# A change to a kernel

A Trainium2 kernel in raw Bass. Each change is traced through the code before it is run; then its result is given, and at the end why.

## The inputs

From the reference program:

~~~python
kernel_name = 'mk_seq_preln_d1_jaxref_r8_96ab4f'
~~~

The reference program's inputs, by name, type and shape:

~~~text
L0_attn_x: float32 [1, 2048, 128]
L0_attn_Wq: float32 [128, 128]
L0_attn_bq: float32 [128]
L0_attn_Wk: float32 [128, 128]
L0_attn_bk: float32 [128]
L0_attn_Wv: float32 [128, 128]
L0_attn_bv: float32 [128]
L0_attn_Wo: float32 [128, 128]
L0_attn_bo: float32 [128]
L0_ffn_w_gate: float32 [352, 128]
L0_ffn_w_up: float32 [352, 128]
L0_ffn_w_down: float32 [128, 352]
~~~

## The kernel

This version passes the check below. Parts that the changes do not touch are left out, as marked.

~~~python
import concourse.bass as bass
from concourse import mybir
from contextlib import ExitStack
def preln_attention_fp4_ffn_kernel(nc, x, Wq, bq, Wk, bk, Wv, bv, Wo, bo, w_gate, w_up, w_down, out):
    fp32, fp16 = mybir.dt.float32, mybir.dt.float16
    ALU, ACT, AX = mybir.AluOpType, mybir.ActivationFunctionType, mybir.AxisListType
    P = 128
    S, D = x.shape[1], x.shape[2]
    NT = S // P
    INNER = w_gate.shape[0]
    BLOCK = 16
    WROWS = 88
    WT = INNER // WROWS
    QC = D + INNER
    HALF = S // 2
    BANK = 512
    EPS = 1e-5
    LAST = 8
    SHRINK = 1.0 - 2.0 ** -22
    MAGIC = 2.0 ** 22
    FLOOR = 1.25
    x_rows = x[0, :, :].rearrange("(p i) d -> p i d", i=NT)
    out_rows = out[0, :, :].rearrange("(p i) d -> p i d", i=NT)
    ctx = ExitStack()
    with ctx:
        def sb(name, shape, dt=fp32):
            return ctx.enter_context(nc.sbuf_tensor(name, shape, dt))
        def sem(name):
            return ctx.enter_context(nc.semaphore(name))
        x_sb = sb("x_sb", [P, NT, D])
        xbo = sb("xbo", [P, NT, D])
# ... lines 32 to 34 left out
        ident = sb("ident", [P, P])
# ... lines 36 to 49 left out
        vo = sb("vo", [P, NT, D])
        wgu_in = sb("wgu_in", [WROWS, 2 * WT, D])
        wd_in = sb("wd_in", [P, INNER])
        wgu_q = sb("wgu_q", [WROWS, 2 * WT, D])
        wgu_a = sb("wgu_a", [WROWS, 2 * WT, D])
        wd_q = sb("wd_q", [P, INNER])
        wd_a = sb("wd_a", [P, INNER])
        wgu_s = sb("wgu_s", [WROWS, 4, 2 * WT * D // BLOCK])
        wd_s = sb("wd_s", [P, 4, INNER // BLOCK])
        wguT = sb("wguT", [P, 2, INNER])
        wdT = sb("wdT", [P, 3, P])
# ... lines 61 to 67 left out
        den = sb("den", [P, 2])
        rden = sb("rden", [P, 2])
# ... lines 70 to 77 left out
        qsrc = sb("qsrc", [P, QC])
        qsc = sb("qsc", [P, 4, QC // BLOCK])
        qv = sb("qv", [P, QC])
        qa = sb("qa", [P, QC])
        qdst = sb("qdst", [P, 2, BANK])
        ffT = sb("ffT", [P, 2, BANK])
        tg = sb("tg", [P, 2, INNER])
        ga = sb("ga", [P, INNER])
        ps = ctx.enter_context(nc.psum_tensor("ps", [P, 8, BANK], fp32))
        flat = ps[:, :, :].rearrange("p b n -> p (b n)")
        scores = [flat[:, 0:HALF], flat[:, HALF:S]]
        RING = 4
        ps_pv, ps_dn = ps[:, 6, 0:D], ps[:, 7, 0:D]
        ps_gate, ps_up = ps[:, 2, 0:INNER], ps[:, 3, 0:INNER]
# ... lines 92 to 98 left out
        s_zero = sem("s_zero")
# ... lines 100 to 106 left out
        s_job = sem("s_job")
        s_up_hi = sem("s_up_hi")
        s_up_lo = sem("s_up_lo")
        s_wq = sem("s_wq")
        s_qk = sem("s_qk")
        s_tanh = sem("s_tanh")
        s_relu = sem("s_relu")
# ... lines 114 to 116 left out
        s_exp = sem("s_exp")
        s_pt = sem("s_pt")
        s_ptc = sem("s_ptc")
        s_pv = sem("s_pv")
        s_x2 = sem("s_x2")
        s_keep = sem("s_keep")
        s_rden = sem("s_rden")
        s_c = sem("s_c")
        s_ve = sem("s_ve")
        s_rs = sem("s_rs")
        s_q = sem("s_q")
        s_v = sem("s_v")
        s_abs = sem("s_abs")
        s_wabs = sem("s_wabs")
        s_xhq = sem("s_xhq")
        s_ft = sem("s_ft")
        s_fc = sem("s_fc")
        s_gate = sem("s_gate")
        s_up = sem("s_up")
        s_tg = sem("s_tg")
        s_ga = sem("s_ga")
        s_h = sem("s_h")
        s_dn = sem("s_dn")
        s_y = sem("s_y")
        block = ctx.enter_context(nc.Block())
        def wait(eng, s, v):
            if not (isinstance(v, int) and v <= 0):
                eng.wait_ge(s, v)
        def tile(t, i):
            return t[:, bass.ds(i, 1), :].rearrange("p a n -> p (a n)")
        def over(t):
            return t.rearrange("p (b a) -> p b a", a=1).broadcast_to([t.shape[0], t.shape[1], BLOCK])
        def blocks(t):
            return t.rearrange("p (b e) -> p b e", e=BLOCK)
        def quant_cols(live, back=0):
            return slice(0 if live(4 + back) else D, QC if live(6 + back) else D)
        def slots(eng, body):
            first, pairs = LAST, (NT - LAST) // 2
            for j in range(first):
                body(j, j % 2, lambda off, j=j: 0 <= j - off < NT)
            with eng.Fori(first, first + 2 * pairs - 1, 2) as j:
                body(j, 0, lambda off: True)
                body(j + 1, 1, lambda off: True)
            for j in range(first + 2 * pairs, NT + LAST):
                body(j, j % 2, lambda off, j=j: 0 <= j - off < NT)
        JOBS = [("x", 0, 4, -1), ("w", 0, 5, -1), ("x", 1, 6, -1), ("k", 0, 7, -1), ("q", 0, 0, -1), ("k", 1, 1, -1),
                ("x", 2, 2, -1),
                ("x", 3, 3, 0), ("k", 2, 4, 0), ("k", 3, 5, 0), ("v", 0, 6, 0), ("v", 1, 7, 0), ("v", 2, 4, 0), ("v", 3, 5, 0),
                ("vo", 0, 6, 1), ("vo", 1, 7, 1), ("vo", 2, 4, 1), ("vo", 3, 5, 1),
                ("q", 1, 6, 2), ("q", 2, 7, 2), ("q", 3, 7, 3), ("gate", 0, 7, 4), ("up", 0, 7, 5), ("down", 0, 7, 6)]
        WITH_REMAINDER = ("x", "w", "k", "q")
        PROJECTIONS = ("k", "q", "v")
        def jobs_of(slot):
            return [n for n, job in enumerate(JOBS) if job[3] == slot]
        def job_at(kind, g):
            return [job[:2] for job in JOBS].index((kind, g))
        def remainders(n):
            return sum(job[0] in WITH_REMAINDER for job in JOBS[:n + 1])
        def wait_out(eng, n):
            eng.wait_ge(s_up_hi, n + 1)
            if JOBS[n][0] in WITH_REMAINDER:
                eng.wait_ge(s_up_lo, remainders(n))
        @block.sync
        def _(sp):
            for c in range(4):
                sp.dma_start(x_sb[:, 4 * c:4 * c + 4, :], x_rows[:, 4 * c:4 * c + 4, :]).then_inc(s_xin[c], 16)
            for n, b in enumerate((bk, bq, bv)):
                sp.dma_start(bias_col[:, n:n + 1], b.rearrange("(p a) -> p a", a=1)).then_inc(s_bias, 16)
            sp.dma_start(bo_rows[:, :], bo.rearrange("(a n) -> a n", a=1).broadcast_to([P, D])).then_inc(s_bo, 16)
            for a, w in enumerate((w_gate, w_up)):
                sp.dma_start(wgu_in[:, WT * a:WT * a + WT, :],
                             w.rearrange("(t p) k -> p t k", p=WROWS)).then_inc(s_wgu, 16)
            sp.dma_start(wd_in[:, :], w_down).then_inc(s_wd, 16)
            def body(j, par, live):
                if live(8):
                    sp.wait_ge(s_y, j - 7)
                    sp.dma_start(tile(out_rows, j - 8), tile(xbo, j - 8)).then_inc(s_store, 16)
            slots(sp, body)
            sp.wait_ge(s_store, 16 * NT)
        @block.gpsimd
        def _(pool):
            nc.gpsimd.memset(ident[:, :], 0.0).then_inc(s_zero, 1)
            pool.wait_ge(s_zero, 1)
            nc.gpsimd.affine_select(out=ident[:, :], in_=ident[:, :], compare_op=ALU.not_equal, fill=1.0,
                                    base=0, pattern=[[-1, P]], channel_multiplier=1).then_inc(s_ident, 1)
            nc.gpsimd.memset(minus_half[:, :], -0.5)
            nc.gpsimd.memset(qdst[:, :, QC:BANK], 0.0).then_inc(s_zero, 1)
            pool.wait_ge(s_zero, 2)
            for c in range(4):
                pool.wait_ge(s_ln1, 9 * (c + 1))
                nc.gpsimd.tensor_tensor(rstd1[:, 4 * c:4 * c + 4], mv1[:, 4 * c:4 * c + 4, 1],
                                        minus_half[:, 0:4], ALU.pow).then_inc(s_rstd1, 1)
            pool.wait_ge(s_bo, 16)
            for i in range(NT):
                if i % 4 == 0:
                    pool.wait_ge(s_xin[i // 4], 16)
                nc.gpsimd.tensor_tensor(xbo[:, i, :], x_sb[:, i, :], bo_rows[:, :], ALU.add).then_inc(s_xbo, 1)
            def theta_half(j, par, h):
                pool.wait_ge(s_u, 2 * j + h + 1)
                cols = slice(h * HALF, (h + 1) * HALF)
                nc.gpsimd.tensor_tensor(theta[:, par, cols], rl[:, par, cols], th1[:, par, cols],
                                        ALU.add).then_inc(s_theta, 1)
            def body(j, par, live):
                if live(5) or live(7):
                    wait(pool, s_ft, j - 6)
                    pool.wait_ge(s_q, 6 * (j - 4))
                    c = quant_cols(live, 1)
                    nc.gpsimd.tensor_tensor(blocks(qdst[:, par ^ 1, c]), blocks(qv[:, c]),
                                            over(qsc[:, 1, c.start // BLOCK:c.stop // BLOCK]), ALU.mult).then_inc(s_xhq, 1)
                if live(4):
                    pool.wait_ge(s_ve, j - 3)
                    wait(pool, s_c, 3 * (j - 4))
                    nc.gpsimd.tensor_tensor(rs2[:, :], ve2[:, :], minus_half[:, 0:1], ALU.pow).then_inc(s_rs, 1)
                if live(1):
                    wait(pool, s_exp, j - 2)
                    theta_half(j - 1, par ^ 1, 1)
                if live(4) or live(6):
                    pool.wait_ge(s_q, 6 * (j - 4) + 4)
                    c = quant_cols(live)
                    nc.gpsimd.tensor_tensor(blocks(qv[:, c]), blocks(qsrc[:, c]),
                                            over(qsc[:, 3, c.start // BLOCK:c.stop // BLOCK]), ALU.mult).then_inc(s_v, 1)
                if live(0):
                    wait(pool, s_exp, j - 1)
                    theta_half(j, par, 0)
            slots(pool, body)
        @block.scalar
        def _(act):
            for n, w in enumerate((Wk, Wq, Wv, Wo)):
                act.dma_start(w_in[:, n, :], w).then_inc(s_w, 16)
            act.wait_ge(s_ident, 1)
            nc.scalar.activation(den[:, 0:1], ident[:, 0:1], ACT.Exp)
            def copy_out(n):
                act.wait_ge(s_job, n + 1)
                kind, g, b, _ = JOBS[n]
                bank = ps[:, b, :]
                cols = slice(g * BANK, (g + 1) * BANK)
                if kind == "w":
                    nc.scalar.copy(wT_hi[:, :, :], bank[:, 0:3 * D].rearrange("p (w n) -> p w n", w=3))
                    ins = nc.scalar.copy(woT[:, :], bank[:, 3 * D:4 * D])
                elif kind == "x":
                    ins = nc.scalar.copy(xnT_hi[:, cols], bank)
                elif kind in PROJECTIONS:
                    if n == job_at("k", 0):
                        act.wait_ge(s_bias, 48)
                    a = PROJECTIONS.index(kind)
                    ins = nc.scalar.activation((kT_hi, qT_hi, vT)[a][:, cols], bank, ACT.Identity,
                                               bias=bias_col[:, a:a + 1])
                elif kind == "vo":
                    ins = nc.scalar.copy(vo[:, 4 * g:4 * g + 4, :], bank.rearrange("p (i n) -> p i n", i=4))
                elif kind == "down":
                    nc.scalar.copy(wdT[:, 0:2, :], bank[:, 0:2 * P].rearrange("p (t n) -> p t n", t=2))
                    ins = nc.scalar.copy(wdT[0:INNER - 2 * P, 2, :], bank[0:INNER - 2 * P, 2 * P:3 * P])
                else:
                    ins = nc.scalar.copy(wguT[:, ("gate", "up").index(kind), :], bank[:, 0:INNER])
                ins.then_inc(s_up_hi, 1)
# ... lines 272 to 284 left out
            def tanhs(i, buf, h):
                cols = slice(h * HALF, (h + 1) * HALF)
                act.wait_ge(s_qk, 2 * i + h + 1)
                wait(act, s_theta, 2 * (i - 2) + h + 1)
                nc.scalar.activation(th1[:, buf, cols], scores[h], ACT.Tanh, scale=0.5)
                nc.scalar.activation(th2[:, buf, cols], scores[h], ACT.Tanh).then_inc(s_tanh, 1)
            def evacuate(j, par, g):
                act.wait_ge(s_pt, 4 * (j - 2) + g + 1)
                if g == 0:
                    wait(act, s_pv, j - 3)
                bank = RING + (par + g + (g > 1)) % 2
                nc.scalar.copy(probT[:, par, g * BANK:(g + 1) * BANK], ps[:, bank, :]).then_inc(s_ptc, 1)
            def body(j, par, live):
                if live(1):
                    tanhs(j - 1, par ^ 1, 1)
                if live(0):
                    tanhs(j, par, 0)
                if isinstance(j, int):
                    if j == 3:
                        act.wait_ge(s_wq, 5)
                        nc.scalar.activation(wgu_a[:, :, :], wgu_q[:, :, :], ACT.Abs, scale=MAGIC).then_inc(s_wabs, 1)
                    if j == 5:
                        act.wait_ge(s_wq, 13)
                        nc.scalar.activation(wd_a[:, :], wd_q[:, :], ACT.Abs, scale=MAGIC).then_inc(s_wabs, 1)
                    for n in jobs_of(j):
                        copy_out(n)
                if isinstance(j, int) and j == 3:
                    act.wait_ge(s_up_hi, job_at("v", 3) + 1)
                    act.wait_ge(s_job, job_at("vo", 3) + 1)
                if live(2):
                    act.wait_ge(s_theta, 2 * (j - 1))
                    act.wait_ge(s_nb, j - 1)
                    wait(act, s_pt, 4 * (j - 3))
                    wait(act, s_rden, j - 3)
                    nc.scalar.activation(prob[:, par, :], theta[:, par, :], ACT.Exp, scale=0.1,
                                         bias=nbias[:, par:par + 1], accum_out=den[:, par:par + 1]).then_inc(s_exp, 1)
                if live(6):
                    act.wait_ge(s_gate, j - 5)
                    wait(act, s_ga, j - 7)
                    nc.scalar.activation(tg[:, par, :], ps_gate, ACT.Tanh, scale=0.5).then_inc(s_tg, 1)
                if live(2):
                    evacuate(j, par, 0)
                    evacuate(j, par, 1)
                if live(5) or live(7):
                    act.wait_ge(s_ft, j - 4)
                    bank = ps[:, RING + par, :]
                    lo, hi = (0 if live(5) else D), (BANK if live(7) else D)
                    nc.scalar.copy(ffT[:, par, lo:hi], bank[:, lo:hi]).then_inc(s_fc, 1)
                if live(2):
                    evacuate(j, par, 2)
                    evacuate(j, par, 3)
                if live(4) or live(6):
                    act.wait_ge(s_v, j - 3)
                    cols = quant_cols(live)
                    nc.scalar.activation(qa[:, cols], qv[:, cols], ACT.Abs, scale=MAGIC).then_inc(s_abs, 1)
            slots(act, body)
        @block.vector
        def _(dve):
            def block_scales(src, sc, steps, base):
                amax, scale, shrunk, inv = (sc[:, n, :] for n in range(4))
                nc.vector.tensor_reduce(amax, blocks(src), AX.X, ALU.max, apply_absolute_value=True).then_inc(steps, 1)
                yield
                dve.wait_ge(steps, base + 1)
                nc.vector.tensor_scalar(shrunk, amax, 1.0 / (6.0 * SHRINK), 1e-12 / SHRINK,
                                        ALU.mult, ALU.max).then_inc(steps, 1)
                nc.vector.tensor_scalar(scale, amax, 1.0 / 6.0, 1e-12, ALU.mult, ALU.max).then_inc(steps, 1)
                yield
                dve.wait_ge(steps, base + 2)
                nc.vector.reciprocal(inv, shrunk).then_inc(steps, 1)
                yield
            def round_fp4(v, a, steps, base, magnitudes, count):
                dve.wait_ge(magnitudes, count)
                nc.vector.scalar_tensor_tensor(out=v, in0=a, scalar=FLOOR * MAGIC, in1=v,
                                               op0=ALU.max, op1=ALU.add).then_inc(steps, 1)
                yield
                dve.wait_ge(steps, base + 1)
                nc.vector.scalar_tensor_tensor(out=v, in0=a, scalar=FLOOR * MAGIC, in1=v,
                                               op0=ALU.max, op1=ALU.subtract, reverse1=True).then_inc(steps, 1)
                yield
# ... lines 364 to 378 left out
            def shift(c):
                dve.wait_ge(s_rstd1, c + 1)
                nc.vector.scalar_tensor_tensor(out=nmr[:, 4 * c - 8:4 * c - 4], in0=mv1[:, 4 * c:4 * c + 4, 0], scalar=-1.0,
                                               in1=rstd1[:, 4 * c:4 * c + 4], op0=ALU.mult, op1=ALU.mult).then_inc(s_nmr, 1)
            def remainder(n):
                dve.wait_ge(s_up_hi, n + 1)
                kind, g, b, _ = JOBS[n]
                bank = ps[:, b, :]
                cols = slice(g * BANK, (g + 1) * BANK)
                if kind == "w":
                    ins = nc.vector.tensor_tensor(wT_lo[:, :, :], bank[:, 0:3 * D].rearrange("p (w n) -> p w n", w=3),
                                                  wT_hi[:, :, :], ALU.subtract)
                elif kind == "x":
                    ins = nc.vector.tensor_tensor(xnT_lo[:, cols], bank, xnT_hi[:, cols], ALU.subtract)
                else:
                    a = PROJECTIONS.index(kind)
                    hi, lo = ((kT_hi, kT_lo), (qT_hi, qT_lo))[a]
                    ins = nc.vector.scalar_tensor_tensor(out=lo[:, cols], in0=bank, scalar=bias_col[:, a:a + 1],
                                                         in1=hi[:, cols], op0=ALU.add, op1=ALU.subtract)
                ins.then_inc(s_up_lo, 1)
# ... lines 399 to 412 left out
            def rows(t):
                return t[:, :, :].rearrange("p t k -> p (t k)")
            def weights():
                dve.wait_ge(s_wgu, 32)
                dve.wait_ge(s_wd, 16)
                for src, sc, v, a, base, count in ((rows(wgu_in), wgu_s, rows(wgu_q), rows(wgu_a), 0, 1),
                                                   (wd_in[:, :], wd_s, wd_q[:, :], wd_a[:, :], 8, 2)):
                    yield from block_scales(src, sc, s_wq, base)
                    dve.wait_ge(s_wq, base + 4)
                    nc.vector.tensor_tensor(blocks(v), blocks(src), over(sc[:, 3, :]), ALU.mult).then_inc(s_wq, 1)
                    yield
                    yield from round_fp4(v, a, s_wq, base + 5, s_wabs, count)
                    dve.wait_ge(s_wq, base + 7)
                    nc.vector.tensor_tensor(blocks(v), blocks(v), over(sc[:, 1, :]), ALU.mult).then_inc(s_wq, 1)
                    yield
            weight_steps = weights()
            WEIGHT_STEPS = {2: 4, 3: 3, 4: 4, 5: 3}
            def relu(i, buf, h):
                cols = slice(h * HALF, (h + 1) * HALF)
                dve.wait_ge(s_tanh, 2 * i + h + 1)
                wait(dve, s_theta, 2 * (i - 2) + h + 1)
                if h == 0:
                    wait(dve, s_nb, i - 1)
                nc.vector.tensor_scalar(rl[:, buf, cols], scores[h], 0.0, None, ALU.max, ALU.max,
                                        accum_out=rmax[:, buf, h:h + 1]).then_inc(s_relu, 1)
            def tanh_sum(i, buf, h):
                cols = slice(h * HALF, (h + 1) * HALF)
                dve.wait_ge(s_tanh, 2 * i + h + 1)
                nc.vector.scalar_tensor_tensor(out=th1[:, buf, cols], in0=th2[:, buf, cols], scalar=1.5,
                                               in1=th1[:, buf, cols], op0=ALU.mult, op1=ALU.add).then_inc(s_u, 1)
# ... lines 443 to 466 left out
            def stage_d(i, par):
                dve.wait_ge(s_tg, i + 1)
                nc.vector.scalar_tensor_tensor(out=ga[:, :], in0=tg[:, par, :], scalar=1.0, in1=ps_gate,
                                               op0=ALU.add, op1=ALU.mult).then_inc(s_ga, 1)
                yield
                dve.wait_ge(s_ga, i + 1)
                dve.wait_ge(s_up, i + 1)
                nc.vector.scalar_tensor_tensor(out=qsrc[:, D:QC], in0=ga[:, :], scalar=0.5, in1=ps_up,
                                               op0=ALU.mult, op1=ALU.mult).then_inc(s_h, 1)
                yield
            def body(j, par, live):
                def layernorm():
                    if live(4):
                        yield from stage_c(j - 4, par)
                def quantization():
                    if live(4):
                        dve.wait_ge(s_c, 3 * (j - 3))
                    if live(6):
                        dve.wait_ge(s_h, j - 5)
                    if live(4) or live(6):
                        wait(dve, s_xhq, j - 4)
                        c = quant_cols(live)
                        yield from block_scales(qsrc[:, c], qsc[:, :, c.start // BLOCK:c.stop // BLOCK],
                                                s_q, 6 * (j - 4))
                def rounding():
                    if live(5) or live(7):
                        c = quant_cols(live, 1)
                        yield from round_fp4(qv[:, c], qa[:, c], s_q, 6 * (j - 5) + 4, s_abs, j - 4)
                ln, quant, fp4 = layernorm(), quantization(), rounding()
                hidden = stage_d(j - 6, par) if live(6) else iter(())
                def advance(steps, count):
                    for _ in range(count):
                        next(steps, None)
                advance(ln, 1)
                advance(fp4, 1)
                advance(ln, 2)
# ... lines 503 to 506 left out
                if live(1):
                    dve.wait_ge(s_relu, 2 * j)
                    wait(dve, s_exp, j - 2)
                    nc.vector.tensor_scalar(nbias[:, par ^ 1:(par ^ 1) + 1], rmax[:, par ^ 1, 0:1],
                                            rmax[:, par ^ 1, 1:2], -0.1, ALU.max, ALU.mult).then_inc(s_nb, 1)
                advance(ln, 1)
                if live(1):
                    tanh_sum(j - 1, par ^ 1, 1)
                if live(0):
                    relu(j, par, 0)
                if isinstance(j, int):
                    for n in jobs_of(j):
                        if JOBS[n][0] in WITH_REMAINDER:
                            remainder(n)
                    for _ in range(WEIGHT_STEPS.get(j, 0)):
                        next(weight_steps, None)
                advance(hidden, 1)
                advance(ln, 1)
                advance(hidden, 1)
                if live(3):
                    dve.wait_ge(s_exp, j - 2)
                    nc.vector.reciprocal(rden[:, par ^ 1:(par ^ 1) + 1],
                                         den[:, par ^ 1:(par ^ 1) + 1]).then_inc(s_rden, 1)
                advance(quant, 2)
                if live(8):
                    dve.wait_ge(s_dn, j - 7)
                    dve.wait_ge(s_keep, j - 7)
                    nc.vector.tensor_tensor(tile(xbo, j - 8), ps_dn, tile(xbo, j - 8), ALU.add).then_inc(s_y, 1)
                advance(quant, 1)
                if live(0):
                    tanh_sum(j, par, 0)
            slots(dve, body)
        @block.tensor
        def _(pe):
            def job(n):
                kind, g, b, _ = JOBS[n]
                for m in range(n - 1, -1, -1):
# ... lines 544 to 573 left out
                else:
                    pe.wait_ge(s_wq, 8)
                    a = ("gate", "up").index(kind)
                    for t in range(WT):
                        ins = nc.tensor.transpose(bank[:, t * WROWS:(t + 1) * WROWS], wgu_q[:, a * WT + t, :],
                                                  ident[0:WROWS, 0:WROWS])
                ins.then_inc(s_job, 1)
            NEEDED = {0: ("k", 1), 1: ("k", 3), 2: ("vo", 3), 3: ("q", 1), 4: ("q", 3), 5: ("gate", 0), 6: ("up", 0),
                      7: ("down", 0)}
            pe.wait_ge(s_ident, 1)
            for n in jobs_of(-1):
                job(n)
            def scores_half(i, h):
                wait(pe, s_tanh, 2 * (i - 1) + h + 1)
                wait(pe, s_relu, 2 * (i - 1) + h + 1)
                if h == 1:
                    wait(pe, s_h, i - 5)
                cols = bass.ts(i, P)
                for q, k, first, last in ((qT_hi, kT_hi, True, False), (qT_hi, kT_lo, False, False),
                                          (qT_lo, kT_hi, False, True)):
                    for b in range(HALF // BANK):
                        c = slice(b * BANK, (b + 1) * BANK)
                        kc = slice(h * HALF + b * BANK, h * HALF + (b + 1) * BANK)
                        ins = nc.tensor.matmul(scores[h][:, c], q[:, cols], k[:, kc], start=first, stop=last)
                ins.then_inc(s_qk, 1)
            def transposes(j, par, g):
                bank = RING + (par + g + (g > 1)) % 2
                for t in range(4 * g, 4 * g + 4):
                    ins = nc.tensor.transpose(ps[:, bank, (t % 4) * P:(t % 4 + 1) * P],
                                              prob[:, par, t * P:(t + 1) * P], ident[:, :])
                ins.then_inc(s_pt, 1)
            def values(j, par, first, count):
                if first == 0:
                    wait(pe, s_x2, j - 3)
                    pe.wait_ge(s_ptc, 4 * (j - 2))
                for t in range(first, first + count):
                    ins = nc.tensor.matmul(ps_pv, probT[:, par ^ 1, t * P:(t + 1) * P], vo[:, t, :],
                                           start=t == 0, stop=t == NT - 1)
                if first + count == NT:
                    ins.then_inc(s_pv, 1)
            def body(j, par, live):
                if isinstance(j, int) and j in NEEDED:
                    n = job_at(*NEEDED[j])
                    pe.wait_ge(s_up_hi, n + 1)
                    pe.wait_ge(s_up_lo, remainders(n))
                if live(1):
                    scores_half(j - 1, 1)
                if live(0):
                    scores_half(j, 0)
                if isinstance(j, int):
                    for n in jobs_of(j):
                        job(n)
                if live(3):
                    values(j, par, 0, 12)
                if live(6) or live(8):
                    pe.wait_ge(s_fc, j - 5)
                if live(6):
                    wait(pe, s_h, j - 6)
                    pe.wait_ge(s_relu, 2 * j if live(1) else 2 * NT)
                    nc.tensor.matmul(ps_gate, ffT[:, par ^ 1, 0:D], wguT[:, 0, :],
                                     start=True, stop=True).then_inc(s_gate, 1)
                    nc.tensor.matmul(ps_up, ffT[:, par ^ 1, 0:D], wguT[:, 1, :], start=True, stop=True).then_inc(s_up, 1)
                if live(8):
                    if isinstance(j, int):
                        wait(pe, s_y, j - 8)
                    for t in range(3):
                        m = min(P, INNER - t * P)
                        ins = nc.tensor.matmul(ps_dn, ffT[0:m, par ^ 1, D + t * P:D + (t + 1) * P], wdT[0:m, t, :],
                                               start=t == 0, stop=t == 2)
                    ins.then_inc(s_dn, 1)
                ffn = live(5) or live(7)
                if live(2):
                    pe.wait_ge(s_exp, j - 1)
                    wait(pe, s_ptc, 4 * (j - 3) + 3)
                    transposes(j, par, 0)
                    wait(pe, s_ptc, 4 * (j - 3) + 4)
                    transposes(j, par, 1)
                if live(3):
                    values(j, par, 12, 2)
                if ffn:
                    if live(2):
                        pe.wait_ge(s_ptc, 4 * (j - 2) + 1)
                    else:
                        pe.wait_ge(s_ptc, 4 * NT)
                        pe.wait_ge(s_fc, j - 5)
                    bank = RING + par
                    pe.wait_ge(s_xhq, j - 4)
                    if isinstance(j, int):
                        pe.wait_ge(s_zero, 2)
                    for t in range(0 if live(5) else 1, 4 if live(7) else 1):
                        ins = nc.tensor.transpose(ps[:, bank, t * P:(t + 1) * P], qdst[:, par ^ 1, t * P:(t + 1) * P],
                                                  ident[:, :])
                    ins.then_inc(s_ft, 1)
                if live(3):
                    values(j, par, 14, 1)
                if live(2):
                    pe.wait_ge(s_ptc, 4 * (j - 2) + 2)
                    transposes(j, par, 2)
                if live(3):
                    values(j, par, 15, 1)
                if live(2):
                    if ffn:
                        pe.wait_ge(s_fc, j - 4)
                    else:
                        pe.wait_ge(s_ptc, 4 * (j - 2) + 1)
                    transposes(j, par, 3)
            slots(pe, body)
_INS = ['L0_attn_x', 'L0_attn_Wq', 'L0_attn_bq', 'L0_attn_Wk', 'L0_attn_bk', 'L0_attn_Wv', 'L0_attn_bv',
        'L0_attn_Wo', 'L0_attn_bo', 'L0_ffn_w_gate', 'L0_ffn_w_up', 'L0_ffn_w_down']
_OUTS = [((1, 2048, 128), 'float32')]
def kernel(**inputs):
# ... lines 685 to 690 left out
    for name in _INS:
        a = _np.ascontiguousarray(inputs[name])
        arrays[f"in_{name}_dram"] = a
        args.append(nc.dram_tensor(f"in_{name}_dram", a.shape, _mybir.dt.from_np(a.dtype), kind="ExternalInput").ap())
    for i, (shape, dtype) in enumerate(_OUTS):
        dt = _mybir.dt.from_np(_np.dtype(dtype))
        args.append(nc.dram_tensor(f"out_{i}_dram", shape, dt, kind="ExternalOutput").ap())
# ... lines 698 to 702 left out
~~~

## The check

Each version is built for the chip and then run in the instruction-level simulator with its race detector on. The run must end, and the outputs must be finite and agree with the reference within bounds. A version can fail by a data race, a semaphore race, a deadlock, NaN or inf, wrong values, a read of memory that it has not written, or a refusal by the build. The simulator fills memory that was never written with NaN and refuses most reads of bytes that still belong to an earlier tile.

## Change 1, to the kernel above

~~~diff
--- before.py
+++ after.py
@@ -150,7 +150,7 @@
             return t.rearrange("p (b e) -> p b e", e=BLOCK)
         def quant_cols(live, back=0):
             return slice(0 if live(4 + back) else D, QC if live(6 + back) else D)
-        def slots(eng, body):
+        def slots(eng, body, tail):
             first, pairs = LAST, (NT - LAST) // 2
             for j in range(first):
                 body(j, j % 2, lambda off, j=j: 0 <= j - off < NT)
@@ -158,16 +158,21 @@
                 body(j, 0, lambda off: True)
                 body(j + 1, 1, lambda off: True)
             for j in range(first + 2 * pairs, NT + LAST):
-                body(j, j % 2, lambda off, j=j: 0 <= j - off < NT)
+                (body if j <= NT else tail)(j, j % 2, lambda off, j=j: 0 <= j - off < NT)
+        def ring_bank(j, par, g):
+            if isinstance(j, int) and j > NT:
+                return (0, 1, RING, RING + 1)[g]
+            return RING + (par + g + (g > 1)) % 2
         JOBS = [("x", 0, 4, -1), ("w", 0, 5, -1), ("x", 1, 6, -1), ("k", 0, 7, -1), ("q", 0, 0, -1), ("k", 1, 1, -1),
                 ("x", 2, 2, -1),
-                ("x", 3, 3, 0), ("k", 2, 4, 0), ("k", 3, 5, 0), ("v", 0, 6, 0), ("v", 1, 7, 0), ("v", 2, 4, 0), ("v", 3, 5, 0),
-                ("vo", 0, 6, 1), ("vo", 1, 7, 1), ("vo", 2, 4, 1), ("vo", 3, 5, 1),
-                ("q", 1, 6, 2), ("q", 2, 7, 2), ("q", 3, 7, 3), ("gate", 0, 7, 4), ("up", 0, 7, 5), ("down", 0, 7, 6)]
+                ("x", 3, 3, 0), ("k", 2, 4, 0), ("k", 3, 5, 0),
+                ("v", 0, 6, 1), ("v", 1, 7, 1), ("v", 2, 4, 1), ("v", 3, 5, 1),
+                ("vo", 0, 6, 2), ("vo", 1, 7, 2), ("vo", 2, 4, 2), ("vo", 3, 5, 2),
+                ("q", 1, 7, 2), ("q", 2, 7, 3), ("q", 3, 7, 4), ("gate", 0, 7, 5), ("up", 0, 7, 6), ("down", 0, 7, 7)]
         WITH_REMAINDER = ("x", "w", "k", "q")
         PROJECTIONS = ("k", "q", "v")
-        def jobs_of(slot):
-            return [n for n, job in enumerate(JOBS) if job[3] == slot]
+        def jobs_of(slot, late=False):
+            return [n for n, job in enumerate(JOBS) if job[3] == slot and (job[0] == "q" and slot >= 0) == late]
         def job_at(kind, g):
             return [job[:2] for job in JOBS].index((kind, g))
         def remainders(n):
@@ -191,7 +196,7 @@
                 if live(8):
                     sp.wait_ge(s_y, j - 7)
                     sp.dma_start(tile(out_rows, j - 8), tile(xbo, j - 8)).then_inc(s_store, 16)
-            slots(sp, body)
+            slots(sp, body, body)
             sp.wait_ge(s_store, 16 * NT)
         @block.gpsimd
         def _(pool):
@@ -216,29 +221,39 @@
                 cols = slice(h * HALF, (h + 1) * HALF)
                 nc.gpsimd.tensor_tensor(theta[:, par, cols], rl[:, par, cols], th1[:, par, cols],
                                         ALU.add).then_inc(s_theta, 1)
-            def body(j, par, live):
+            def fp4_rows(j, par, live):
                 if live(5) or live(7):
                     wait(pool, s_ft, j - 6)
                     pool.wait_ge(s_q, 6 * (j - 4))
                     c = quant_cols(live, 1)
                     nc.gpsimd.tensor_tensor(blocks(qdst[:, par ^ 1, c]), blocks(qv[:, c]),
                                             over(qsc[:, 1, c.start // BLOCK:c.stop // BLOCK]), ALU.mult).then_inc(s_xhq, 1)
+            def inverse_deviation(j, live):
                 if live(4):
                     pool.wait_ge(s_ve, j - 3)
                     wait(pool, s_c, 3 * (j - 4))
                     nc.gpsimd.tensor_tensor(rs2[:, :], ve2[:, :], minus_half[:, 0:1], ALU.pow).then_inc(s_rs, 1)
-                if live(1):
-                    wait(pool, s_exp, j - 2)
-                    theta_half(j - 1, par ^ 1, 1)
+            def scaled_rows(j, live):
                 if live(4) or live(6):
                     pool.wait_ge(s_q, 6 * (j - 4) + 4)
                     c = quant_cols(live)
                     nc.gpsimd.tensor_tensor(blocks(qv[:, c]), blocks(qsrc[:, c]),
                                             over(qsc[:, 3, c.start // BLOCK:c.stop // BLOCK]), ALU.mult).then_inc(s_v, 1)
+            def body(j, par, live):
+                fp4_rows(j, par, live)
+                inverse_deviation(j, live)
+                if live(1):
+                    wait(pool, s_exp, j - 2)
+                    theta_half(j - 1, par ^ 1, 1)
+                scaled_rows(j, live)
                 if live(0):
                     wait(pool, s_exp, j - 1)
                     theta_half(j, par, 0)
-            slots(pool, body)
+            def tail(j, par, live):
+                inverse_deviation(j, live)
+                fp4_rows(j, par, live)
+                scaled_rows(j, live)
+            slots(pool, body, tail)
         @block.scalar
         def _(act):
             for n, w in enumerate((Wk, Wq, Wv, Wo)):
@@ -292,25 +307,14 @@
                 act.wait_ge(s_pt, 4 * (j - 2) + g + 1)
                 if g == 0:
                     wait(act, s_pv, j - 3)
-                bank = RING + (par + g + (g > 1)) % 2
+                bank = ring_bank(j, par, g)
                 nc.scalar.copy(probT[:, par, g * BANK:(g + 1) * BANK], ps[:, bank, :]).then_inc(s_ptc, 1)
-            def body(j, par, live):
-                if live(1):
-                    tanhs(j - 1, par ^ 1, 1)
-                if live(0):
-                    tanhs(j, par, 0)
-                if isinstance(j, int):
-                    if j == 3:
-                        act.wait_ge(s_wq, 5)
-                        nc.scalar.activation(wgu_a[:, :, :], wgu_q[:, :, :], ACT.Abs, scale=MAGIC).then_inc(s_wabs, 1)
-                    if j == 5:
-                        act.wait_ge(s_wq, 13)
-                        nc.scalar.activation(wd_a[:, :], wd_q[:, :], ACT.Abs, scale=MAGIC).then_inc(s_wabs, 1)
-                    for n in jobs_of(j):
-                        copy_out(n)
-                if isinstance(j, int) and j == 3:
-                    act.wait_ge(s_up_hi, job_at("v", 3) + 1)
-                    act.wait_ge(s_job, job_at("vo", 3) + 1)
+            def half_tanh(j, par, live):
+                if live(6):
+                    act.wait_ge(s_gate, j - 5)
+                    wait(act, s_ga, j - 7)
+                    nc.scalar.activation(tg[:, par, :], ps_gate, ACT.Tanh, scale=0.5).then_inc(s_tg, 1)
+            def probabilities(j, par, live):
                 if live(2):
                     act.wait_ge(s_theta, 2 * (j - 1))
                     act.wait_ge(s_nb, j - 1)
@@ -318,26 +322,60 @@
                     wait(act, s_rden, j - 3)
                     nc.scalar.activation(prob[:, par, :], theta[:, par, :], ACT.Exp, scale=0.1,
                                          bias=nbias[:, par:par + 1], accum_out=den[:, par:par + 1]).then_inc(s_exp, 1)
-                if live(6):
-                    act.wait_ge(s_gate, j - 5)
-                    wait(act, s_ga, j - 7)
-                    nc.scalar.activation(tg[:, par, :], ps_gate, ACT.Tanh, scale=0.5).then_inc(s_tg, 1)
-                if live(2):
-                    evacuate(j, par, 0)
-                    evacuate(j, par, 1)
+            def evacuate_ffn(j, par, live):
                 if live(5) or live(7):
                     act.wait_ge(s_ft, j - 4)
                     bank = ps[:, RING + par, :]
                     lo, hi = (0 if live(5) else D), (BANK if live(7) else D)
                     nc.scalar.copy(ffT[:, par, lo:hi], bank[:, lo:hi]).then_inc(s_fc, 1)
-                if live(2):
-                    evacuate(j, par, 2)
-                    evacuate(j, par, 3)
+            def magnitudes(j, live):
                 if live(4) or live(6):
                     act.wait_ge(s_v, j - 3)
                     cols = quant_cols(live)
                     nc.scalar.activation(qa[:, cols], qv[:, cols], ACT.Abs, scale=MAGIC).then_inc(s_abs, 1)
-            slots(act, body)
+            def body(j, par, live):
+                if isinstance(j, int) and j == 0:
+                    for n in jobs_of(j):
+                        copy_out(n)
+                if live(1):
+                    tanhs(j - 1, par ^ 1, 1)
+                if live(0):
+                    tanhs(j, par, 0)
+                if isinstance(j, int):
+                    if j == 4:
+                        act.wait_ge(s_wq, 5)
+                        nc.scalar.activation(wgu_a[:, :, :], wgu_q[:, :, :], ACT.Abs, scale=MAGIC).then_inc(s_wabs, 1)
+                    if j == 6:
+                        act.wait_ge(s_wq, 13)
+                        nc.scalar.activation(wd_a[:, :], wd_q[:, :], ACT.Abs, scale=MAGIC).then_inc(s_wabs, 1)
+                    if j > 0:
+                        for n in jobs_of(j):
+                            copy_out(n)
+                if isinstance(j, int) and j == 3:
+                    act.wait_ge(s_up_hi, job_at("v", 3) + 1)
+                    act.wait_ge(s_job, job_at("vo", 3) + 1)
+                probabilities(j, par, live)
+                if isinstance(j, int):
+                    for n in jobs_of(j, late=True):
+                        copy_out(n)
+                half_tanh(j, par, live)
+                if live(2):
+                    evacuate(j, par, 0)
+                    evacuate(j, par, 1)
+                evacuate_ffn(j, par, live)
+                if live(2):
+                    evacuate(j, par, 2)
+                    evacuate(j, par, 3)
+                magnitudes(j, live)
+            def tail(j, par, live):
+                half_tanh(j, par, live)
+                probabilities(j, par, live)
+                if live(2):
+                    for g in range(4):
+                        evacuate(j, par, g)
+                evacuate_ffn(j, par, live)
+                magnitudes(j, live)
+            slots(act, body, tail)
         @block.vector
         def _(dve):
             def block_scales(src, sc, steps, base):
@@ -426,7 +464,7 @@
                     nc.vector.tensor_tensor(blocks(v), blocks(v), over(sc[:, 1, :]), ALU.mult).then_inc(s_wq, 1)
                     yield
             weight_steps = weights()
-            WEIGHT_STEPS = {2: 4, 3: 3, 4: 4, 5: 3}
+            WEIGHT_STEPS = {2: 2, 3: 2, 4: 3, 5: 4, 6: 3}
             def relu(i, buf, h):
                 cols = slice(h * HALF, (h + 1) * HALF)
                 dve.wait_ge(s_tanh, 2 * i + h + 1)
@@ -474,29 +512,47 @@
                 nc.vector.scalar_tensor_tensor(out=qsrc[:, D:QC], in0=ga[:, :], scalar=0.5, in1=ps_up,
                                                op0=ALU.mult, op1=ALU.mult).then_inc(s_h, 1)
                 yield
+            def layernorm(j, par, live):
+                if live(4):
+                    yield from stage_c(j - 4, par)
+            def quantization(j, live):
+                if live(4):
+                    dve.wait_ge(s_c, 3 * (j - 3))
+                if live(6):
+                    dve.wait_ge(s_h, j - 5)
+                if live(4) or live(6):
+                    wait(dve, s_xhq, j - 4)
+                    c = quant_cols(live)
+                    yield from block_scales(qsrc[:, c], qsc[:, :, c.start // BLOCK:c.stop // BLOCK], s_q, 6 * (j - 4))
+            def rounding(j, live):
+                if live(5) or live(7):
+                    c = quant_cols(live, 1)
+                    yield from round_fp4(qv[:, c], qa[:, c], s_q, 6 * (j - 5) + 4, s_abs, j - 4)
+            def hidden_layer(j, par, live):
+                if live(6):
+                    yield from stage_d(j - 6, par)
+            def inverse_denominators(j, par, live):
+                if live(3):
+                    dve.wait_ge(s_exp, j - 2)
+                    nc.vector.reciprocal(rden[:, par ^ 1:(par ^ 1) + 1],
+                                         den[:, par ^ 1:(par ^ 1) + 1]).then_inc(s_rden, 1)
+            def result(j, live):
+                if live(8):
+                    dve.wait_ge(s_dn, j - 7)
+                    dve.wait_ge(s_keep, j - 7)
+                    nc.vector.tensor_tensor(tile(xbo, j - 8), ps_dn, tile(xbo, j - 8), ALU.add).then_inc(s_y, 1)
+            def advance(steps, count):
+                for _ in range(count):
+                    next(steps, None)
+            def remainders_of(j, late=False):
+                if isinstance(j, int):
+                    for n in jobs_of(j, late):
+                        if JOBS[n][0] in WITH_REMAINDER:
+                            remainder(n)
             def body(j, par, live):
-                def layernorm():
-                    if live(4):
-                        yield from stage_c(j - 4, par)
-                def quantization():
-                    if live(4):
-                        dve.wait_ge(s_c, 3 * (j - 3))
-                    if live(6):
-                        dve.wait_ge(s_h, j - 5)
-                    if live(4) or live(6):
-                        wait(dve, s_xhq, j - 4)
-                        c = quant_cols(live)
-                        yield from block_scales(qsrc[:, c], qsc[:, :, c.start // BLOCK:c.stop // BLOCK],
-                                                s_q, 6 * (j - 4))
-                def rounding():
-                    if live(5) or live(7):
-                        c = quant_cols(live, 1)
-                        yield from round_fp4(qv[:, c], qa[:, c], s_q, 6 * (j - 5) + 4, s_abs, j - 4)
-                ln, quant, fp4 = layernorm(), quantization(), rounding()
-                hidden = stage_d(j - 6, par) if live(6) else iter(())
-                def advance(steps, count):
-                    for _ in range(count):
-                        next(steps, None)
+                ln, quant, fp4 = layernorm(j, par, live), quantization(j, live), rounding(j, live)
+                hidden = hidden_layer(j, par, live)
+                remainders_of(j)
                 advance(ln, 1)
                 advance(fp4, 1)
                 advance(ln, 2)
@@ -514,28 +570,30 @@
                     tanh_sum(j - 1, par ^ 1, 1)
                 if live(0):
                     relu(j, par, 0)
-                if isinstance(j, int):
-                    for n in jobs_of(j):
-                        if JOBS[n][0] in WITH_REMAINDER:
-                            remainder(n)
-                    for _ in range(WEIGHT_STEPS.get(j, 0)):
-                        next(weight_steps, None)
                 advance(hidden, 1)
                 advance(ln, 1)
                 advance(hidden, 1)
-                if live(3):
-                    dve.wait_ge(s_exp, j - 2)
-                    nc.vector.reciprocal(rden[:, par ^ 1:(par ^ 1) + 1],
-                                         den[:, par ^ 1:(par ^ 1) + 1]).then_inc(s_rden, 1)
+                inverse_denominators(j, par, live)
                 advance(quant, 2)
-                if live(8):
-                    dve.wait_ge(s_dn, j - 7)
-                    dve.wait_ge(s_keep, j - 7)
-                    nc.vector.tensor_tensor(tile(xbo, j - 8), ps_dn, tile(xbo, j - 8), ALU.add).then_inc(s_y, 1)
+                result(j, live)
                 advance(quant, 1)
                 if live(0):
                     tanh_sum(j, par, 0)
-            slots(dve, body)
+                remainders_of(j, late=True)
+                if isinstance(j, int):
+                    advance(weight_steps, WEIGHT_STEPS.get(j, 0))
+            def tail(j, par, live):
+                ln, quant, fp4 = layernorm(j, par, live), quantization(j, live), rounding(j, live)
+                hidden = hidden_layer(j, par, live)
+                inverse_denominators(j, par, live)
+                advance(ln, 5)
+                advance(fp4, 2)
+                advance(ln, 1)
+                advance(hidden, 2)
+                advance(quant, 2)
+                result(j, live)
+                advance(quant, 1)
+            slots(dve, body, tail)
         @block.tensor
         def _(pe):
             def job(n):
@@ -578,8 +636,10 @@
                         ins = nc.tensor.transpose(bank[:, t * WROWS:(t + 1) * WROWS], wgu_q[:, a * WT + t, :],
                                                   ident[0:WROWS, 0:WROWS])
                 ins.then_inc(s_job, 1)
-            NEEDED = {0: ("k", 1), 1: ("k", 3), 2: ("vo", 3), 3: ("q", 1), 4: ("q", 3), 5: ("gate", 0), 6: ("up", 0),
-                      7: ("down", 0)}
+            def wait_jobs(kind, g):
+                n = job_at(kind, g)
+                pe.wait_ge(s_up_hi, n + 1)
+                pe.wait_ge(s_up_lo, remainders(n))
             pe.wait_ge(s_ident, 1)
             for n in jobs_of(-1):
                 job(n)
@@ -597,7 +657,7 @@
                         ins = nc.tensor.matmul(scores[h][:, c], q[:, cols], k[:, kc], start=first, stop=last)
                 ins.then_inc(s_qk, 1)
             def transposes(j, par, g):
-                bank = RING + (par + g + (g > 1)) % 2
+                bank = ring_bank(j, par, g)
                 for t in range(4 * g, 4 * g + 4):
                     ins = nc.tensor.transpose(ps[:, bank, (t % 4) * P:(t % 4 + 1) * P],
                                               prob[:, par, t * P:(t + 1) * P], ident[:, :])
@@ -611,11 +671,40 @@
                                            start=t == 0, stop=t == NT - 1)
                 if first + count == NT:
                     ins.then_inc(s_pv, 1)
+            def gate_up(j, par, live):
+                if live(6):
+                    pe.wait_ge(s_fc, j - 5)
+                    wait(pe, s_h, j - 6)
+                    pe.wait_ge(s_relu, 2 * j if live(1) else 2 * NT)
+                    nc.tensor.matmul(ps_gate, ffT[:, par ^ 1, 0:D], wguT[:, 0, :],
+                                     start=True, stop=True).then_inc(s_gate, 1)
+                    nc.tensor.matmul(ps_up, ffT[:, par ^ 1, 0:D], wguT[:, 1, :], start=True, stop=True).then_inc(s_up, 1)
+            def down(j, par, live):
+                if live(8):
+                    pe.wait_ge(s_fc, j - 5)
+                    if isinstance(j, int):
+                        wait(pe, s_y, j - 8)
+                    for t in range(3):
+                        m = min(P, INNER - t * P)
+                        ins = nc.tensor.matmul(ps_dn, ffT[0:m, par ^ 1, D + t * P:D + (t + 1) * P], wdT[0:m, t, :],
+                                               start=t == 0, stop=t == 2)
+                    ins.then_inc(s_dn, 1)
+            def ffn_transposes(j, par, live):
+                if live(5) or live(7):
+                    pe.wait_ge(s_xhq, j - 4)
+                    if isinstance(j, int):
+                        pe.wait_ge(s_zero, 2)
+                    for t in range(0 if live(5) else 1, 4 if live(7) else 1):
+                        ins = nc.tensor.transpose(ps[:, RING + par, t * P:(t + 1) * P],
+                                                  qdst[:, par ^ 1, t * P:(t + 1) * P], ident[:, :])
+                    ins.then_inc(s_ft, 1)
             def body(j, par, live):
-                if isinstance(j, int) and j in NEEDED:
-                    n = job_at(*NEEDED[j])
-                    pe.wait_ge(s_up_hi, n + 1)
-                    pe.wait_ge(s_up_lo, remainders(n))
+                ffn = live(5) or live(7)
+                if isinstance(j, int):
+                    if j < 2:
+                        wait_jobs("k", 1 + 2 * j)
+                    if j == 4:
+                        wait_jobs("q", 1)
                 if live(1):
                     scores_half(j - 1, 1)
                 if live(0):
@@ -623,25 +712,14 @@
                 if isinstance(j, int):
                     for n in jobs_of(j):
                         job(n)
+                    if j == 2:
+                        wait_jobs("vo", 3)
+                    if j == 6:
+                        wait_jobs("up", 0)
                 if live(3):
                     values(j, par, 0, 12)
-                if live(6) or live(8):
-                    pe.wait_ge(s_fc, j - 5)
-                if live(6):
-                    wait(pe, s_h, j - 6)
-                    pe.wait_ge(s_relu, 2 * j if live(1) else 2 * NT)
-                    nc.tensor.matmul(ps_gate, ffT[:, par ^ 1, 0:D], wguT[:, 0, :],
-                                     start=True, stop=True).then_inc(s_gate, 1)
-                    nc.tensor.matmul(ps_up, ffT[:, par ^ 1, 0:D], wguT[:, 1, :], start=True, stop=True).then_inc(s_up, 1)
-                if live(8):
-                    if isinstance(j, int):
-                        wait(pe, s_y, j - 8)
-                    for t in range(3):
-                        m = min(P, INNER - t * P)
-                        ins = nc.tensor.matmul(ps_dn, ffT[0:m, par ^ 1, D + t * P:D + (t + 1) * P], wdT[0:m, t, :],
-                                               start=t == 0, stop=t == 2)
-                    ins.then_inc(s_dn, 1)
-                ffn = live(5) or live(7)
+                gate_up(j, par, live)
+                down(j, par, live)
                 if live(2):
                     pe.wait_ge(s_exp, j - 1)
                     wait(pe, s_ptc, 4 * (j - 3) + 3)
@@ -651,19 +729,8 @@
                 if live(3):
                     values(j, par, 12, 2)
                 if ffn:
-                    if live(2):
-                        pe.wait_ge(s_ptc, 4 * (j - 2) + 1)
-                    else:
-                        pe.wait_ge(s_ptc, 4 * NT)
-                        pe.wait_ge(s_fc, j - 5)
-                    bank = RING + par
-                    pe.wait_ge(s_xhq, j - 4)
-                    if isinstance(j, int):
-                        pe.wait_ge(s_zero, 2)
-                    for t in range(0 if live(5) else 1, 4 if live(7) else 1):
-                        ins = nc.tensor.transpose(ps[:, bank, t * P:(t + 1) * P], qdst[:, par ^ 1, t * P:(t + 1) * P],
-                                                  ident[:, :])
-                    ins.then_inc(s_ft, 1)
+                    pe.wait_ge(s_ptc, 4 * (j - 2) + 1)
+                ffn_transposes(j, par, live)
                 if live(3):
                     values(j, par, 14, 1)
                 if live(2):
@@ -677,7 +744,27 @@
                     else:
                         pe.wait_ge(s_ptc, 4 * (j - 2) + 1)
                     transposes(j, par, 3)
-            slots(pe, body)
+                if isinstance(j, int):
+                    for n in jobs_of(j, late=True):
+                        job(n)
+                    if j == 7:
+                        wait_jobs("down", 0)
+            def tail(j, par, live):
+                gate_up(j, par, live)
+                if live(3):
+                    values(j, par, 0, NT)
+                if live(2):
+                    pe.wait_ge(s_exp, j - 1)
+                    pe.wait_ge(s_ptc, 4 * (j - 2))
+                    pe.wait_ge(s_fc, j - 5)
+                    for g in range(4):
+                        transposes(j, par, g)
+                down(j, par, live)
+                pe.wait_ge(s_ptc, 4 * NT)
+                if live(5) or live(7):
+                    pe.wait_ge(s_fc, j - 5)
+                ffn_transposes(j, par, live)
+            slots(pe, body, tail)
 _INS = ['L0_attn_x', 'L0_attn_Wq', 'L0_attn_bq', 'L0_attn_Wk', 'L0_attn_bk', 'L0_attn_Wv', 'L0_attn_bv',
         'L0_attn_Wo', 'L0_attn_bo', 'L0_ffn_w_gate', 'L0_ffn_w_up', 'L0_ffn_w_down']
 _OUTS = [((1, 2048, 128), 'float32')]
~~~

### Trace

1. The diff in order.
 - `slots` takes a `tail`, used for j = 17..23 (NT = 16, `LAST` = 8).
 - `ring_bank` gives PSUM banks 0, 1, 4, 5 when j > 16.
 - `JOBS` is re-slotted: v to slot 1, vo to slot 2, q1/q2/q3 to slots 2/3/4 in bank 7, gate/up/down to 5/6/7. `jobs_of` gains `late`.
 - sync passes `body` twice.
 - gpsimd: split into helpers plus a tail (qdst, qv, rs2, `s_xhq`, `s_rs`, `s_v`).
 - scalar: helpers; slot 0 copies go before tanhs, late copies go after `probabilities`, and the Abs of the weights moves to j = 4 and 6; tail.
 - vector: helpers; `WEIGHT_STEPS` changes, `remainders_of` is early and late, tail.
 - tensor: `wait_jobs` replaces `NEEDED`; gate, down and transposes become helpers; late jobs go at the end of `body`; tail.

2. Job numbers. Slot -1 holds 0..6, slot 0 holds 7 (x3, bank 3), 8 (k2, bank 4), 9 (k3, bank 5). Slot 1 holds 10..13 (v), slot 2 holds 14..17 (vo) and 18 (q1), then 19 (q2), 20 (q3), 21 gate, 22 up, 23 down. `jobs_of(2)` is [14..17]; `jobs_of(2, late=True)` is [18]. For slot -1 the q job has `slot >= 0` false, so it stays in the ordinary list.

3. Slot 0. PE waits for k1, issues `scores_half(0, 0)` into banks 0 and 1, then jobs 7, 8, 9. ACT copies 7..9 before `tanhs(0, 0)`. DVE calls `remainders_of(0)` first. Does ACT's `act.wait_ge(s_job, 10)` depend on a tanh? PE needs no tanh for i = 0, since the waited value is at most 0, so jobs 7..9 can issue. Bank 3 is rewritten by `scores_half(0, 1)` only after `wait_jobs("k", 3)`. The bodies of some `job` waits are left out. From the printed lines, slot 0 moves on.

4. Slot 1. PE: `scores_half(0, 1)`, `scores_half(1, 0)` waiting for `s_tanh` 1 and `s_relu` 1, then jobs 10..13. ACT: both tanhs, then the copies of 10..13. Both engines list scores before jobs, so the orders agree, and `s_job` reaches 14.

5. Slot 2 on PE, in program order: `scores_half(1, 1)`, `scores_half(2, 0)`, jobs 14..17 (`s_job` = 18), and `wait_jobs("vo", 3)`, which needs `s_up_hi` 18. Next comes `pe.wait_ge(s_exp, 1)`, `transposes(2, 0, 0)` into bank 4 and `transposes(2, 0, 1)` into bank 5; their `s_ptc` waits have values -1 and 0 and are skipped. `live(3)` and `ffn` are false. Then `pe.wait_ge(s_ptc, 4 * (j - 2) + 2)`, value 2, before `transposes(2, 0, 2)`. Then the wait for `s_ptc` 1 and `transposes(2, 0, 3)`. Only after all of this comes `for n in jobs_of(j, late=True): job(n)`, which is job 18.

6. Slot 2 on ACT, in program order: `tanhs(1, 1)`, `tanhs(2, 0)`, copies 14..17 (`s_up_hi` = 18), `probabilities` (`s_exp` = 1). Then `for n in jobs_of(j, late=True): copy_out(n)`, n = 18. `copy_out` begins with `act.wait_ge(s_job, n + 1)`, value 19. After it come `half_tanh` (not live) and `evacuate(2, 0, 0)` and `evacuate(2, 0, 1)`, which raise `s_ptc` to 1 and 2.

7. Can either wait be met otherwise? `s_job` is 18 after job 17, and every `job` ends with a single `ins.then_inc(s_job, 1)`, so 19 needs job 18 on PE. PE cannot reach job 18 before `s_ptc` is 2. The printed increment of `s_ptc` is the one in `evacuate`, which stands behind `copy_out(18)` on ACT. Could ACT pass the blocked wait? The Trainium skill's TensorE page gives ACT a strict FIFO and PE only a pull-ahead of weight loads, so neither stream steps over its wait. PE holds at `s_ptc` >= 2 with the value 0; ACT holds at `s_job` >= 19 with the value 18. This is a closed cycle.

8. Was this cycle present before? Earlier, job 18 was issued on PE in slot 2 ahead of the transposes, and ACT copied it ahead of Exp, so both engines agreed. The change puts the PE side after `transposes(j, par, 3)` but the ACT side before the evacuations. Slots 3 and 4 repeat it: at j = 3, PE needs `s_ptc` 6 before job 19, while ACT wants `s_job` 20 before its evacuations.

9. Does anything race before then? In slot 2, banks 4 and 5 are transposed into only after `wait_jobs("vo", 3)`, so ACT has finished with them. DVE's late remainder of q1 waits for `s_up_hi` 19 and merely stalls. The weight steps for slot 2 come after it on DVE and stall as well. No unordered access is seen.

10. Tail, briefly, at j = 17. Transposes into banks 0 and 1 follow `s_exp` 16 and the `s_relu` 32 wait of `gate_up`, so the last scores have been read. Banks 4 and 5 follow `s_ptc` 60 and `s_fc` 12. `evacuate` waits for `s_pv` 14 before rewriting probT[1]. PE's `values` waits for `s_x2` 14, coming from `stage_c(13)`, whose lines are left out. On DVE, `fp4` moves behind five layernorm steps; the pool tail puts `inverse_deviation` first, which matches. `s_ptc` 64 is reachable, since ACT evacuates all four groups before its ffn copy. At j = 22 and 23, `down` waits for `s_fc` 17 and 18, both produced. The tail holds on the printed lines, but it is never reached.

11. Weighing. The slot 2 cycle uses fixed counts and the two streams' program order, so it holds on every schedule and comes before any output. The left-out lines of `job` can only add waits on PE, not remove the one on `s_ptc`. The forecast is a run that stops with PE waiting for `s_ptc` 2, ACT for `s_job` 19, and the other engines behind them.

Verdict before the run: it deadlocks (chance of passing: 3 in 100).

### Result

The version deadlocked.

~~~text
DeadlockException: Deadlock detected!
simulate(): machine quiescent with 28 timeline(s) still parked — deadlock:
  core 0 I-161: parked on SemWait { wait: SyncWait { sync_type: semaphore, id: 126, ant_name: Some("s_u"), wait_mode: sem_ge_imm, wait_value: Some(6), wait_reg: None }, receive_overhead_ns: 35 }
  core 0 I-1695: parked on SemWait { wait: SyncWait { sync_type: semaphore, id: 130, ant_name: Some("s_ptc"), wait_mode: sem_ge_imm, wait_value: Some(2), wait_reg: None }, receive_overhead_ns: 29 }
  core 0 I-2516: parked on SemWait { wait: SyncWait { sync_type: semaphore, id: 151, ant_name: Some("s_y"), wait_mode: sem_ge_reg, wait_value: None, wait_reg: Some("SP_tmp_68") }, receive_overhead_ns: 0 }
  core 0 I-416: parked on SemWait { wait: SyncWait { sync_type: semaphore, id: 118, ant_name: Some("s_job"), wait_mode: sem_ge_imm, wait_value: Some(19), wait_reg: None }, receive_overhead_ns: 8 }
[cut]
~~~

## Trying a fix

Steps 5 to 7 found it: I-1695 is parked on `s_ptc` 2, ahead of job 18, and I-416 on `s_job` 19, ahead of the evacuations. Slots 3 and 4 repeat the order. The PE loop over late jobs must precede its waits for evacuations of the same slot.

~~~diff
--- before.py
+++ after.py
@@ -721,4 +721,7 @@
                 gate_up(j, par, live)
                 down(j, par, live)
+                if isinstance(j, int):
+                    for n in jobs_of(j, late=True):
+                        job(n)
                 if live(2):
                     pe.wait_ge(s_exp, j - 1)
@@ -746,6 +749,4 @@
                     transposes(j, par, 3)
                 if isinstance(j, int):
-                    for n in jobs_of(j, late=True):
-                        job(n)
                     if j == 7:
                         wait_jobs("down", 0)
~~~

Jobs 18, 19 and 20 now precede the transposes of slots 2, 3 and 4, so ACT can copy them after Exp and then evacuate. The bank 7 reuse of jobs 19 and 20 likely waits for the previous slot's remainder on DVE, which needs nothing later. No count changes, and bank 7 meets `down` only from slot 8. Left-out storage or waits may still clash with the later q projections, and the tail has not yet run; both are moderate risks. Chance of passing: 77 in 100.

The patched version passed the check.

The pass confirms that PE and ACT agree on the late jobs in slots 2 to 4 and that the tail completes; the patched version was not run on a chip. The patch cures the fault, giving up the late jobs' place behind PE's transposes. "Must precede" is too strong: ACT's late `copy_out` loop could instead follow `evacuate(j, par, 3)`. The forecast's "likely" on bank 7 guesses at left-out lines of `job`.

## Why change 1 failed

Where two in-order engines each wait for the other, at least one of them has to give the signal that the other needs before it reaches its own wait. The rule follows from the counts and the program order in steps 5 to 7. Before the change, `for n in jobs_of(j)` stood ahead of the transposes on PE and ahead of Exp and the evacuations on ACT.

A chip would likely hang too (not run): the waits are in the program, and the Trainium skill's page on debugging hangs lists an unsatisfiable set of semaphore waits as a cause.

The trace in hindsight. The forecast was right. Steps 5 to 7 decided it. Step 7's "every `job` ends with a single `ins.then_inc(s_job, 1)`" rests partly on left-out lines of `job`; the parked wait at 19 fits it. Step 3's left-out waits proved harmless, since the run reached slot 2. Step 8's repeats in slots 3 and 4 were not reached in the failing version; in the patched version PE's late jobs precede the transposes there too. Step 10's reading of the tail rests partly on the left-out `stage_c`. The failing run never got there, but the patch leaves the tail unchanged and the patched version passes in the simulator.

To carry over. When a change moves a producer's job to a later point in one engine's slot, list what that engine now waits for before it, and check that the consumer engine issues those increments ahead of its own wait for the job.
